# A change to a kernel

A Trainium2 kernel in Tile for eight cores. Each change is traced through the code before it is run; then its result is given, and at the end why.

## The inputs

From the reference program:

~~~python
kernel_name = 'mk_xattn_ffn_d1_seqx_r4_e2babb'
~~~

The reference program's inputs, by name, type and shape, before any split over the cores:

~~~text
x: bfloat16 [8, 512, 256]
ctx_1024: bfloat16 [8, 1601, 256]
L0_xattn_Wq: bfloat16 [256, 256]
L0_xattn_Wk: bfloat16 [256, 256]
L0_xattn_Wv: bfloat16 [256, 256]
L0_xattn_Wo: bfloat16 [256, 256]
L0_ffn_gate_w: bfloat16 [16, 256]
L0_ffn_Wg: bfloat16 [16, 512, 256]
L0_ffn_Wu: bfloat16 [16, 512, 256]
L0_ffn_Wd: bfloat16 [16, 256, 512]
L0_ffn_Ws_g: bfloat16 [512, 256]
L0_ffn_Ws_u: bfloat16 [512, 256]
L0_ffn_Ws_d: bfloat16 [256, 512]
~~~

## The kernel

This version passes the check below.

~~~python
import ml_dtypes
import numpy as np
import concourse.bass as bass
import concourse.tile as tile
from concourse import mybir
BF = mybir.dt.bfloat16
F16 = mybir.dt.float16
F32 = mybir.dt.float32
ALU = mybir.AluOpType
ACTF = mybir.ActivationFunctionType
AX = mybir.AxisListType
L, D, S, H, E, FF = 512, 256, 1601, 16, 16, 512
NS = 13
CAP = 64
CHS = [(0, 256), (256, 128), (384, 128)]
def input_shard_spec():
    ax = ("core_a", "core_b", "hbm")
    return {"x": (ax, None, None), "ctx_1024": (ax, None, None)}
def _consts(nc):
    p = np.arange(128)
    bf = np.zeros((128, 128 + 64 + 128 + 128), np.float32)
    bf[:, 0:128] = np.eye(128)
    bf[:, 128:192] = np.arange(1, 65)[None]
    bf[:, 192:320] = (p[:, None] <= p[None, :])
    bf[:, 320:448] = 1.0
    f = np.zeros((128, 128 + 8 + 32), np.float32)
    f[:, 0:128] = np.eye(128)
    f[:, 128] = np.where((p // 16) % 2 == 1, -1.0, 0.0)
    f[:, 136:168] = np.stack([p < 64, p >= 64], -1)[:, None, None, :].repeat(8, 1).repeat(2, 2).reshape(128, 32)
    return (nc.inline_tensor(bf.astype(ml_dtypes.bfloat16), name="cbf"),
            nc.inline_tensor(f, name="cf32"))
def kernel(tc, ins, outs):
    nc = tc.nc
    x, ctx = ins["x"], ins["ctx_1024"]
    out = outs[0]
    cbf_d, cf_d = _consts(nc)
    from contextlib import ExitStack
    es = ExitStack()
    with es:
        per = es.enter_context(tc.tile_pool(name="per", bufs=1))
        wk = es.enter_context(tc.tile_pool(name="wk", bufs=2))
        att_es = ExitStack()
        att = att_es.enter_context(tc.tile_pool(name="att", bufs=1))
        xr = per.tile([128, 4, D], BF, name="xr")
        nc.scalar.dma_start(out=xr[:], in_=x[0].rearrange("(t p) d -> p t d", p=128))
        cbf = per.tile([128, 448], BF, name="cbf")
        cf = per.tile([128, 168], F32, name="cf")
        mh = per.tile([128, 1], F32, name="mh")
        nc.gpsimd.memset(mh[:], -0.5)
        nc.gpsimd.dma_start(out=cf[:], in_=cf_d[:, :])
        nc.gpsimd.dma_start(out=cbf[:], in_=cbf_d[:, :])
        idb, iota1, tri, onesb = cbf[:, 0:128], cbf[:, 128:192], cbf[:, 192:320], cbf[:, 320:448]
        idf, mq, halfm = cf[:, 0:128], cf[:, 128:129], cf[:, 136:168]
        mhalf = mh[:]
        KC = [(0, 512), (512, 1024), (1024, 1536), (1536, S)]
        ctxT = [att.tile([128, 2, 512 if i < 3 else 80], BF, name=f"ctxT{i}") for i in range(4)]
        WkT = att.tile([128, 2, D], BF, name="WkT")
        WqT = att.tile([128, 2, D], BF, name="WqT")
        WvT = att.tile([128, 2, D], BF, name="WvT")
        gwT = per.tile([128, 2, E], BF, name="gwT")
        WsgT = per.tile([128, 2, FF], BF, name="WsgT")
        WsuT = per.tile([128, 2, FF], BF, name="WsuT")
        WsdT = per.tile([128, 4, D], BF, name="WsdT")
        wo_n = att.tile([128, 2, D], BF, name="wo_n")
        WgT = per.tile([128, 2, E * FF], BF, name="WgT")
        WuT = per.tile([128, 2, E * FF], BF, name="WuT")
        WdT = per.tile([128, 4, E * D], BF, name="WdT")
        tr = nc.sync.dma_start_transpose
        tr(out=WkT[:], in_=ins["L0_xattn_Wk"][:, :])
        nc.scalar.dma_start_transpose(out=WqT[:], in_=ins["L0_xattn_Wq"][:, :])
        tr(out=ctxT[0][:], in_=ctx[0, 0:512, :])
        nc.scalar.dma_start_transpose(out=WvT[:], in_=ins["L0_xattn_Wv"][:, :])
        tr(out=ctxT[1][:], in_=ctx[0, 512:1024, :])
        tr(out=ctxT[2][:], in_=ctx[0, 1024:1536, :])
        tr(out=ctxT[3][:, :, 0:64], in_=ctx[0, 1536:1600, :])
        with nc.allow_non_contiguous_dma(reason="one context row into columns"):
            nc.gpsimd.dma_start(out=ctxT[3][:, :, 64:65],
                                in_=ctx[0, 1600:1601, :].rearrange("o (k p) -> p k o", p=128))
        nc.gpsimd.dma_start(out=wo_n[:], in_=ins["L0_xattn_Wo"].rearrange("(k p) c -> p k c", p=128))
        tr(out=gwT[:], in_=ins["L0_ffn_gate_w"][:, :])
        tr(out=WsgT[:], in_=ins["L0_ffn_Ws_g"][:, :])
        tr(out=WsuT[:], in_=ins["L0_ffn_Ws_u"][:, :])
        tr(out=WsdT[:], in_=ins["L0_ffn_Ws_d"][:, :])
        Wgf = ins["L0_ffn_Wg"].rearrange("e f d -> (e f) d")
        Wuf = ins["L0_ffn_Wu"].rearrange("e f d -> (e f) d")
        Wdf = ins["L0_ffn_Wd"].rearrange("e d f -> (e d) f")
        for i in range(8):
            a, b = i * 2 * FF, (i + 1) * 2 * FF
            tr(out=WgT[:, :, a:b], in_=Wgf[a:b, :])
            tr(out=WuT[:, :, a:b], in_=Wuf[a:b, :])
            a, b = i * 2 * D, (i + 1) * 2 * D
            tr(out=WdT[:, :, a:b], in_=Wdf[a:b, :])
        vt = [att.tile([128, 2, H, 32], BF, name=f"vt{i}") for i in range(7)]
        x1 = [per.tile([128, D], F32, name=f"x1_{i}") for i in range(4)]
        hnb = per.tile([128, 4, D], BF, name="hnb")
        hTh = [per.tile([128, 2, 128], BF, name=f"hTh{i}") for i in range(4)]
        hTl = [att.tile([128, 2, 128], BF, name=f"hTl{i}") for i in range(4)]
        psm = per.tile([128, 4, E], F32, name="psm")
        pTa = att.tile([E, 384], F32, name="pTa")
        pTb = att.tile([E, 128], F32, name="pTb")
        topa = att.tile([E, 64], F32, name="topa")
        topb = att.tile([E, 64], F32, name="topb")
        wrk = [att.tile([E, 384], F32, name=f"wrk{i}") for i in range(2)]
        thr = per.tile([E, 1], F32, name="thr")
        WoTd = per.tile([128, 4, D], BF, name="WoTd")
        wod = att.tile([128, 2, 4, 128], BF, name="wod")
        ones_c = att.tile([128, 1], BF, name="ones_c")
        nc.gpsimd.memset(ones_c[:], 1.0)
        vsum = [att.tile([128, 1], F32, name=f"vsum{g}") for g in range(4)]
        def layernorm_stats(src, nt):
            st = wk.tile([128, nt, 6], F32, name="st", tag="st")
            mv = wk.tile([128, nt, 2], F32, name="mv", tag="mv")
            for t in range(nt):
                nc.vector.bn_stats(out=st[:, t, :], in_=src[:, t, :])
                nc.vector.bn_aggr(out=mv[:, t, :], in_=st[:, t, :])
            ve = wk.tile([128, nt], F32, name="ve", tag="ve")
            rs = wk.tile([128, nt], F32, name="rs", tag="rs")
            nc.vector.tensor_scalar(out=ve[:], in0=mv[:, :, 1], scalar1=1e-5, scalar2=None, op0=ALU.add)
            nc.gpsimd.tensor_tensor(out=rs[:], in0=ve[:], in1=mhalf.to_broadcast([128, nt]), op=ALU.pow)
            return mv, rs
        ET = mybir.EngineType
        ps_a = es.enter_context(tc.tile_pool(name="ps_a", bufs=2, space=bass.MemoryType.PSUM))
        ps_b = es.enter_context(tc.tile_pool(name="ps_b", bufs=1, space=bass.MemoryType.PSUM))
        ps_o = es.enter_context(tc.tile_pool(name="ps_o", bufs=1, space=bass.MemoryType.PSUM))
        ps_p = es.enter_context(tc.tile_pool(name="ps_p", bufs=1, space=bass.MemoryType.PSUM))
        rr = [0]
        def scbank(nm="sc"):
            rr[0] += 1
            if rr[0] % 3 == 0:
                return ps_b.tile([128, 2, 512], F32, name=nm, tag="scb")
            return ps_a.tile([128, 2, 512], F32, name=nm, tag="sca")
        with tc.tile_pool(name="pp", bufs=7) as pp, \
             tc.tile_pool(name="kq", bufs=1) as kq, \
             tc.tile_pool(name="oe", bufs=1) as oe, \
             tc.manual_schedule(engines={ET.PE, ET.Activation, ET.DVE}):
            WkD = [att.tile([128, 2, 4, 2, 16], BF, name=f"WkD{g}") for g in range(4)]
            WqD = [att.tile([128, 2, 4, 2, 16], BF, name=f"WqD{g}") for g in range(4)]
            def dup(dst, srcT, g, eng):
                for k in range(2):
                    v = srcT[:, k, 64 * g:64 * g + 64].rearrange("d (h c) -> d h c", c=16)
                    eng.tensor_copy(out=dst[g][:, k], in_=v.unsqueeze(2).to_broadcast([128, 4, 2, 16]))
            def pbank(big, nm):
                if big:
                    return scbank(nm)[:, 0, :]
                t = ps_p.tile([128, 512], F32, name=nm, tag="pp")
                return t[:, :]
            kts = {}
            qts = {}
            def kproj(g, ci, big=False, act=False):
                n = KC[ci][1] - KC[ci][0]
                ps = pbank(big, "kps")[:, 0:n]
                for k in range(2):
                    nc.tensor.matmul(ps, lhsT=WkD[g][:, k], rhs=ctxT[ci][:, k, 0:n], start=(k == 0), stop=(k == 1))
                kt = kq.tile([128, n], F16, name=f"kt{ci}", tag=f"kt{g}_{ci}")
                if act:
                    nc.scalar.copy(out=kt[:], in_=ps)
                else:
                    nc.vector.tensor_copy(out=kt[:], in_=ps)
                kts[g, ci] = kt
            xnT = [att.tile([128, 2, 2, ln], BF, name=f"xnT{c}") for c, (_, ln) in enumerate(CHS)]
            lnst = {}
            def ln1_s(c):
                a, ln = CHS[c]
                lnst[c] = layernorm_stats(xr[:, a // 128:(a + ln) // 128, :], ln // 128)
            def ln1_t(c, t, act=False):
                a, ln = CHS[c]
                mv, rs = lnst[c]
                xn = wk.tile([128, D], F32, name="xn", tag="xn")
                nc.vector.tensor_scalar(out=xn[:], in0=xr[:, a // 128 + t, :], scalar1=mv[:, t, 0:1],
                                        scalar2=rs[:, t:t + 1], op0=ALU.subtract, op1=ALU.mult)
                tp = pbank(act, "xtp")
                for k in range(2):
                    nc.tensor.transpose(tp[:, 128 * k:128 * k + 128], xn[:, 128 * k:128 * k + 128], idf)
                tv = tp[:, 0:256].rearrange("d (k t) -> d k t", k=2)
                sl = slice(t * 128, (t + 1) * 128)
                if act:
                    nc.scalar.copy(out=xnT[c][:, 0, :, sl], in_=tv)
                else:
                    nc.vector.tensor_copy(out=xnT[c][:, 0, :, sl], in_=tv)
                nc.vector.tensor_sub(out=xnT[c][:, 1, :, sl], in0=tv, in1=xnT[c][:, 0, :, sl])
            def qproj(g, c, big=False):
                n = CHS[c][1]
                ps = pbank(big, "qps")[:, 0:n]
                m = 0
                for k in range(2):
                    for hl in range(2):
                        nc.tensor.matmul(ps, lhsT=WqD[g][:, k], rhs=xnT[c][:, hl, k, :], start=(m == 0), stop=(m == 3))
                        m += 1
                hi = wk.tile([128, 256], F16, name="qhi", tag="qhi")
                nc.vector.tensor_copy(out=hi[:, 0:n], in_=ps)
                qt = kq.tile([128, n], F16, name="qt", tag=f"qt{g}_{c}")
                nc.vector.scalar_tensor_tensor(out=qt[:], in0=hi[:, 0:n], scalar=mq, in1=ps, op0=ALU.mult, op1=ALU.add)
                qts[g, c] = qt
            def vproj(i, big=False, act=False):
                ps = pbank(big, "vps")
                n = 128 if i < 6 else 65
                ng = 2 if i < 6 else 1
                for a in range(ng):
                    s = 2 * i + a
                    for k in range(2):
                        nc.tensor.matmul(ps[0:n, 256 * a:256 * a + 256],
                                         lhsT=ctxT[s // 4][:, k, (s % 4) * 128:(s % 4) * 128 + n], rhs=WvT[:, k, :],
                                         start=(k == 0), stop=(k == 1))
                psv = ps[0:n, 0:256 * ng].rearrange("s (a h c) -> s a h c", a=ng, h=H)
                if act:
                    nc.scalar.copy(out=vt[i][0:n, 0:ng, :, 0:16], in_=psv)
                else:
                    nc.vector.tensor_copy(out=vt[i][0:n, 0:ng, :, 0:16], in_=psv)
                nc.vector.tensor_sub(out=vt[i][0:n, 0:ng, :, 16:32], in0=psv, in1=vt[i][0:n, 0:ng, :, 0:16])
            def vs_item(g):
                ps = pbank(False, "vsps")
                for s in range(NS):
                    m = 128 if s < 12 else 65
                    nc.tensor.matmul(ps[:, 0:1], lhsT=vt[s // 2][0:m, s % 2, 4 * g:4 * g + 4, :], rhs=ones_c[0:m, :],
                                     start=(s == 0), stop=(s == 12))
                nc.vector.tensor_copy(out=vsum[g][:], in_=ps[:, 0:1])
            def prep_wo():
                for k in range(2):
                    src = wo_n[:, k, :].rearrange("o (g h c) -> o g h c", g=4, h=4)
                    dst = wod[:, k, :, :].rearrange("o g (h r c) -> o g h r c", h=4, r=2)
                    for r in range(2):
                        nc.gpsimd.tensor_copy(out=dst[:, :, :, r, :], in_=src)
            def wo_tr(g):
                t = ps_p.tile([128, 1024], BF, name="wotp", tag="pp")
                for k in range(2):
                    nc.tensor.transpose(t[:, 128 * k:128 * k + 128], wod[:, k, g, :], idb)
                nc.vector.tensor_scalar(out=WoTd[:, g, :], in0=t[:, 0:256], scalar1=0.5, scalar2=None, op0=ALU.mult)
            ohl = {}
            pend = []
            def units(c):
                ln = CHS[c][1]
                per_u = 512 // ln
                sl = list(range(NS - 1))
                gr = [sl[i:i + per_u] for i in range(0, NS - 1, per_u)] + [[NS - 1]]
                return [(g, c, ln, sp) for g in range(4) for sp in gr]
            ots = {}
            def issue_av():
                (g, c, ln, sp), pts = pend.pop(0)
                if (g, c) not in ots:
                    ots[g, c] = ps_o.tile([128, 512], F32, name="ot", tag="o")
                ot = ots[g, c]
                for ai, s in enumerate(sp):
                    m = 128 if s < 12 else 65
                    for j in range(4):
                        nc.tensor.matmul(ot[32 * j:32 * j + 32, 0:ln], lhsT=vt[s // 2][0:m, s % 2, 4 * g + j, :],
                                         rhs=pts[j // 2][0:m, j % 2, ai * ln:(ai + 1) * ln],
                                         start=(s == 0), stop=(s == 12), skip_group_check=True)
                if sp[-1] == 12:
                    oh = oe.tile([128, ln], BF, name=f"oh{g}", tag=f"oh{g}{ln}")
                    ol = oe.tile([128, ln], BF, name=f"ol{g}", tag=f"ol{g}{ln}")
                    nc.vector.tensor_scalar(out=oh[:], in0=ot[:, 0:ln], scalar1=vsum[g][:], scalar2=None, op0=ALU.add)
                    nc.vector.scalar_tensor_tensor(out=ol[:], in0=ot[:, 0:ln], scalar=vsum[g][:], in1=oh[:],
                                                   op0=ALU.add, op1=ALU.subtract)
                    ohl[g, c] = (oh, ol)
            def run_unit(u, items, lag):
                g, c, ln, sp = u
                m = 128 if sp[0] < 12 else 65
                ns = len(sp)
                qt = qts[g, c]
                pts = []
                for p2 in range(2):
                    sc = scbank()
                    for ai, s in enumerate(sp):
                        for hh in range(2):
                            j = 2 * p2 + hh
                            nc.tensor.matmul(sc[0:m, hh, ai * ln:(ai + 1) * ln],
                                             lhsT=kts[g, s // 4][32 * j:32 * j + 32, (s % 4) * 128:(s % 4) * 128 + m],
                                             rhs=qt[32 * j:32 * j + 32, :], start=True, stop=True,
                                             tile_position=(32 * j, 0))
                    pt = pp.tile([128, 2, 512], F16, name="pt", tag="pt")
                    nc.scalar.activation(out=pt[0:m, :, 0:ns * ln], in_=sc[0:m, :, 0:ns * ln], func=ACTF.Tanh, scale=0.125)
                    pts.append(pt)
                pend.append((u, pts))
                while len(pend) > lag:
                    issue_av()
                for fn in items:
                    fn()
            def post_a(c, t):
                a = CHS[c][0]
                ps = pbank(False, "x1ps")
                n = 0
                for g in range(4):
                    for src in ohl[g, c]:
                        nc.tensor.matmul(ps[:, 0:D], lhsT=src[:, t * 128:(t + 1) * 128],
                                         rhs=WoTd[:, g, :], start=(n == 0), stop=(n == 7))
                        n += 1
                tt = a // 128 + t
                nc.vector.tensor_add(out=x1[tt][:], in0=ps[:, 0:D], in1=xr[:, tt, :])
            hns = {}
            def post_n(tt):
                st = wk.tile([128, 6], F32, name="st2", tag="st2")
                mv = wk.tile([128, 2], F32, name="mv2", tag="mv2")
                nc.vector.bn_stats(out=st[:], in_=x1[tt][:])
                nc.vector.bn_aggr(out=mv[:], in_=st[:])
                ve = wk.tile([128, 1], F32, name="ve2", tag="ve2")
                rs = wk.tile([128, 1], F32, name="rs2", tag="rs2")
                nc.vector.tensor_scalar(out=ve[:], in0=mv[:, 1:2], scalar1=1e-5, scalar2=None, op0=ALU.add)
                nc.gpsimd.tensor_tensor(out=rs[:], in0=ve[:], in1=mhalf, op=ALU.pow)
                hns[tt] = (mv, rs)
            def post_h(tt):
                mv, rs = hns[tt]
                hn = wk.tile([128, D], F32, name="hn", tag="xn")
                nc.vector.tensor_scalar(out=hn[:], in0=x1[tt][:], scalar1=mv[:, 0:1],
                                        scalar2=rs[:], op0=ALU.subtract, op1=ALU.mult)
                nc.gpsimd.tensor_copy(out=hnb[:, tt, :], in_=hn[:])
                tp = pbank(False, "htp")
                for k in range(2):
                    nc.tensor.transpose(tp[:, 128 * k:128 * k + 128], hn[:, 128 * k:128 * k + 128], idf)
                tv = tp[:, 0:256].rearrange("d (k t) -> d k t", k=2)
                nc.vector.tensor_copy(out=hTh[tt][:], in_=tv)
                nc.vector.tensor_sub(out=hTl[tt][:], in0=tv, in1=hTh[tt][:])
            zs = {}
            def post_c1(tts):
                nt = len(tts)
                lgp = pbank(False, "lg")
                for i, tt in enumerate(tts):
                    n = 0
                    for k in range(2):
                        for src in (hTh[tt], hTl[tt]):
                            nc.tensor.matmul(lgp[:, i * E:(i + 1) * E], lhsT=src[:, k, :], rhs=gwT[:, k, :],
                                             start=(n == 0), stop=(n == 3))
                            n += 1
                lg = lgp[:, 0:nt * E].rearrange("p (t e) -> p t e", t=nt)
                z = wk.tile([128, nt, E], F32, name="z", tag=f"z{nt}")
                mx = wk.tile([128, nt], F32, name="mx", tag=f"mx{nt}")
                nc.vector.reduce_max(out=mx[:], in_=lg, axis=AX.X)
                nc.vector.tensor_sub(out=z[:], in0=lg, in1=mx[:].unsqueeze(2).to_broadcast([128, nt, E]))
                zs[tts[0]] = z
            def post_c2(tts):
                nt = len(tts)
                z = zs[tts[0]]
                sa = wk.tile([128, 2, nt, E], F32, name="sa", tag=f"sa{nt}")
                nc.scalar.activation(out=sa[:, 1], in_=z[:], func=ACTF.Sigmoid, scale=-1.0)
                nc.scalar.activation(out=sa[:, 0], in_=z[:], func=ACTF.Sigmoid)
                ri = wk.tile([128, nt, E], F32, name="ri", tag=f"ri{nt}")
                nc.vector.reciprocal(out=ri[:], in_=sa[:, 1])
                ee = wk.tile([128, nt, E], F32, name="ee", tag=f"ee{nt}")
                nc.vector.tensor_mul(out=ee[:], in0=sa[:, 0], in1=ri[:])
                s8 = wk.tile([128, nt, 16], F32, name="s8", tag=f"s8{nt}")
                nc.vector.tensor_add(out=s8[:, :, 0:8], in0=ee[:, :, 0:8], in1=ee[:, :, 8:16])
                for (o, n, d) in ((0, 4, 8), (8, 2, 12), (12, 1, 14)):
                    v = s8[:, :, o:o + 2 * n].rearrange("p t (n two) -> p t n two", two=2)
                    nc.vector.tensor_add(out=s8[:, :, d:d + n], in0=v[:, :, :, 0], in1=v[:, :, :, 1])
                nc.vector.reciprocal(out=s8[:, :, 15], in_=s8[:, :, 14])
                nc.vector.tensor_mul(out=psm[:, tts[0]:tts[0] + nt, :], in0=ee[:],
                                     in1=s8[:, :, 15:16].to_broadcast([128, nt, E]))
            def post_d(tts, dst, off):
                nt = len(tts)
                pt = pbank(False, "ptp")
                for i, tt in enumerate(tts):
                    nc.tensor.transpose(pt[0:E, 128 * i:128 * i + 128], psm[:, tt, :], idf)
                nc.vector.tensor_copy(out=dst[:, off:off + 128 * nt], in_=pt[0:E, 0:128 * nt])
            cur = {}
            def sort_round(r, src, n, top):
                c_ = src[:, 0:n] if r == 0 else cur["v"]
                nc.vector.max(out=top[:, 8 * r:8 * r + 8], in_=c_)
                if r < 7:
                    nx = wrk[r % 2][:, 0:n]
                    nc.vector.match_replace(out=nx, in_to_replace=top[:, 8 * r:8 * r + 8], in_values=c_, imm_value=-1.0)
                    cur["v"] = nx
            warm = att.tile([128, 512], BF, name="warm")
            nc.vector.memset(warm[:], 0.0)
            wps_ = pbank(True, "wrm")
            for _ in range(12):
                nc.tensor.matmul(wps_, lhsT=warm[:, 0:128], rhs=warm[:], start=True, stop=True)
            ln1_s(0)
            dup(WkD, WkT, 0, nc.vector)
            kproj(0, 0, True, True)
            ln1_t(0, 0, True)
            ln1_t(0, 1, True)
            dup(WqD, WqT, 0, nc.vector)
            vproj(0, True, True)
            kproj(0, 1, True, True)
            qproj(0, 0, True)
            vproj(1, True, True)
            for g in range(1, 4):
                dup(WkD, WkT, g, nc.gpsimd)
                dup(WqD, WqT, g, nc.gpsimd)
            prep_wo()
            P = lambda f, *a: (lambda: f(*a))
            V, K, Q, LS, LT, VS, WO = (lambda i: P(vproj, i)), (lambda g, ci: P(kproj, g, ci)), (lambda g, c: P(qproj, g, c)), \
                (lambda c: P(ln1_s, c)), (lambda c, t: P(ln1_t, c, t)), (lambda g: P(vs_item, g)), (lambda g: P(wo_tr, g))
            SR = lambda r: P(sort_round, r, pTa, 384, topa)
            plan = {
                0: [V(2), K(0, 2)], 1: [V(3)], 2: [V(4), K(0, 3)], 3: [V(5)], 4: [V(6)], 5: [K(1, 0)], 6: [Q(1, 0)],
                7: [VS(0), K(1, 1)], 9: [K(1, 2)], 10: [VS(1)], 11: [K(1, 3)], 12: [K(2, 0)], 13: [Q(2, 0)],
                14: [K(2, 1)], 15: [VS(2)], 16: [K(2, 2)], 17: [VS(3)], 18: [K(2, 3)], 19: [K(3, 0)], 20: [Q(3, 0)],
                21: [K(3, 1), LS(1)], 22: [K(3, 2)], 23: [LT(1, 0)], 24: [K(3, 3)], 25: [Q(0, 1)], 26: [Q(1, 1)],
                27: [WO(0)], 28: [WO(1)], 29: [WO(2)], 30: [Q(2, 1), WO(3)], 31: [Q(3, 1)],
                32: [P(post_a, 0, 0)], 33: [P(post_a, 0, 1), P(post_n, 0), P(post_n, 1)], 35: [P(post_h, 0)], 36: [P(post_h, 1)],
                38: [P(post_c1, (0, 1))], 39: [P(post_c2, (0, 1))], 41: [P(post_d, (0, 1), pTa, 0), LS(2)],
                42: [LT(2, 0)], 43: [Q(0, 2)], 44: [Q(1, 2)], 46: [P(post_a, 1, 0), P(post_n, 2)], 47: [Q(2, 2)],
                48: [P(post_h, 2)], 49: [Q(3, 2)], 50: [P(post_c1, (2,))], 51: [P(post_c2, (2,))],
                53: [P(post_d, (2,), pTa, 256)], 54: [SR(0), SR(1)], 55: [SR(2), SR(3)], 56: [SR(4), SR(5)], 57: [SR(6), SR(7)],
            }
            allu = [u for c in range(3) for u in units(c)]
            for i, u in enumerate(allu):
                run_unit(u, plan.get(i, []), 2 if i < len(allu) - 2 else 1)
            issue_av()
            acc = ps_b.tile([128, 2, 512], F32, name="acc", tag="scb")
            def sgu(t):
                w = ps_a.tile([128, 2, 512], F32, name="sgu", tag="sca")
                for i, wt in enumerate((WsgT, WsuT)):
                    for k in range(2):
                        nc.tensor.matmul(w[:, i, :], lhsT=hTh[t][:, k, :], rhs=wt[:, k, :], start=(k == 0), stop=(k == 1))
                return w
            def smid(w):
                gu = pp.tile([128, 2, 512], BF, name="sgu2", tag="pt")
                hh = pp.tile([128, 512], BF, name="shh", tag="pt")
                nc.scalar.activation(out=gu[:, 0, :], in_=w[:, 0, :], func=ACTF.Gelu)
                nc.scalar.copy(out=gu[:, 1, :], in_=w[:, 1, :])
                nc.gpsimd.tensor_tensor(out=hh[:], in0=gu[:, 1, :], in1=gu[:, 0, :], op=ALU.mult)
                return hh
            def str_(hh):
                hp = ps_o.tile([128, 4, 128], BF, name="shp", tag="o")
                for f in range(4):
                    nc.tensor.transpose(hp[:, f, :], hh[:, 128 * f:128 * f + 128], idb)
                hT = pp.tile([128, 4, 128], BF, name="shT", tag="pt")
                nc.scalar.copy(out=hT[:], in_=hp[:])
                return hT
            def sdn(t, hT):
                for f in range(4):
                    nc.tensor.matmul(acc[:, t // 2, (t % 2) * 256:(t % 2) * 256 + 256], lhsT=hT[:, f, :], rhs=WsdT[:, f, :],
                                     start=(f == 0 and t % 2 == 0), stop=False, skip_group_check=True)
            post_a(2, 0)
            w0 = sgu(0)
            post_n(3)
            post_h(3)
            w1 = sgu(1)
            post_c1((3,))
            post_c2((3,))
            post_d((3,), pTb, 0)
            for r in range(8):
                sort_round(r, pTb, 128, topb)
            h0 = smid(w0)
            h1 = smid(w1)
            t0_ = str_(h0)
            w2 = sgu(2)
            t1_ = str_(h1)
            w3 = sgu(3)
            sdn(0, t0_)
            h2 = smid(w2)
            sdn(1, t1_)
            t2_ = str_(h2)
            h3 = smid(w3)
            sdn(2, t2_)
            t3_ = str_(h3)
            sdn(3, t3_)
            mg = att.tile([E, 64], F32, name="mg")
            nc.vector.tensor_max(out=mg[:], in0=topa[:], in1=topb[:, ::-1])
            nc.vector.tensor_reduce(out=thr[:], in_=mg[:], axis=AX.X, op=ALU.min)
        att_es.close()
        ex = es.enter_context(tc.tile_pool(name="ex", bufs=1))
        ex2 = es.enter_context(tc.tile_pool(name="ex2", bufs=2))
        xtT = ex.tile([128, 2, E * CAP], BF, name="xtT")
        cmbT = [ex.tile([128, L], BF, name=f"cmbT{i}") for i in range(8)]
        wcol = ex.tile([128, 8], F32, name="wcol")
        mine = ex.tile([128, 4 * D], BF, name="mine")
        every = ex.tile([128, 8, 4 * D], BF, name="every")
        oneh = [[ex.tile([128, 8, CAP], BF, name=f"oneh{t}{hf}") for hf in range(2)] for t in range(4)]
        with tc.manual_schedule(engines={ET.PE, ET.Activation, ET.DVE}):
            psp = ex.tile([128, 4, 2, E], BF, name="psp")
            nc.gpsimd.tensor_copy(out=psp[:, :, 0, :], in_=psm[:])
            nc.gpsimd.tensor_sub(out=psp[:, :, 1, :], in0=psm[:], in1=psp[:, :, 0, :])
            thp = ps_p.tile([128, 512], F32, name="thp", tag="pp")
            nc.tensor.transpose(thp[:, 0:E], thr[:].to_broadcast([E, 128]), idf[0:E, 0:E])
            m2 = ex.tile([128, 4, 2, E], BF, name="m2")
            thb = thp[:, 0:E].unsqueeze(1).to_broadcast([128, 4, E])
            nc.vector.tensor_tensor(out=m2[:, :, 0, :], in0=psm[:], in1=thb, op=ALU.is_gt)
            nc.vector.tensor_tensor(out=m2[:, :, 1, :], in0=psm[:], in1=thb, op=ALU.is_equal)
            cps = ps_p.tile([128, 512], F32, name="cps", tag="pp")
            for t in range(4):
                o = cps[:, 32 * t:32 * t + 32]
                for t2 in range(t + 1):
                    nc.tensor.matmul(o, lhsT=(tri if t2 == t else onesb), rhs=m2[:, t2], start=(t2 == 0), stop=(t2 == t))
            for t in range(4):
                nc.tensor.matmul(cps[:, 128:144], lhsT=onesb, rhs=m2[:, t, 0, :], start=(t == 0), stop=(t == 3))
            ng = ex.tile([128, E], F32, name="ng")
            nc.vector.tensor_copy(out=ng[:], in_=cps[:, 128:144])
            cpv = cps[:, 0:128].rearrange("p (t a e) -> p t a e", t=4, a=2)
            s1 = ex.tile([128, 4, E], F32, name="s1")
            s2 = ex.tile([128, 4, E], F32, name="s2")
            slot = ex.tile([128, 4, E], BF, name="slot")
            nc.vector.tensor_add(out=s2[:], in0=cpv[:, :, 1, :], in1=ng[:].unsqueeze(1).to_broadcast([128, 4, E]))
            nc.vector.tensor_mul(out=s1[:], in0=cpv[:, :, 0, :], in1=m2[:, :, 0, :])
            nc.vector.tensor_mul(out=s2[:], in0=s2[:], in1=m2[:, :, 1, :])
            nc.vector.tensor_add(out=slot[:], in0=s1[:], in1=s2[:])
            def dispatch(hf):
                w = ps_a.tile([128, 2, 512], F32, name="xtp", tag="sca")
                for k in range(2):
                    for t in range(4):
                        nc.tensor.matmul(w[:, k, :], lhsT=hnb[:, t, 128 * k:128 * k + 128], rhs=oneh[t][hf][:],
                                         start=(t == 0), stop=(t == 3))
                    nc.scalar.copy(out=xtT[:, k, 512 * hf:512 * hf + 512], in_=w[:, k, :])
            for hf in range(2):
                for t in range(4):
                    nc.vector.tensor_tensor(out=oneh[t][hf][:], in0=iota1.unsqueeze(1).to_broadcast([128, 8, CAP]),
                                            in1=slot[:, t, 8 * hf:8 * hf + 8].unsqueeze(2).to_broadcast([128, 8, CAP]),
                                            op=ALU.is_equal)
            gus, hTs, ews = {}, {}, {}
            def GU(pr):
                w = ps_a.tile([128, 2, 512], F32, name="gu", tag="sca")
                for i, wt in enumerate((WgT, WuT)):
                    for k in range(2):
                        for b in range(2):
                            e = 2 * pr + b
                            nc.tensor.matmul(w[64 * b:64 * b + 64, i, :], lhsT=xtT[:, k, e * CAP:(e + 1) * CAP],
                                             rhs=wt[:, k, e * FF:(e + 1) * FF], start=(k == 0), stop=(k == 1), skip_group_check=True)
                ge = ex2.tile([128, 512], BF, name="ge", tag="ge")
                nc.scalar.activation(out=ge[:], in_=w[:, 0, :], func=ACTF.Gelu)
                hh = ex2.tile([128, 512], BF, name="hh", tag="hh")
                nc.vector.tensor_mul(out=hh[:], in0=w[:, 1, :], in1=ge[:])
                gus[pr] = hh
            def T(pr):
                hp = ps_o.tile([128, 4, 128], BF, name="hp", tag="o")
                for f in range(4):
                    nc.tensor.transpose(hp[:, f, :], gus[pr][:, 128 * f:128 * f + 128], idb)
                hT = ex2.tile([128, 4, 128], BF, name="hT", tag="hT")
                nc.vector.tensor_copy(out=hT[:], in_=hp[:])
                hTs[pr] = hT
            def CT(pr):
                cp = ps_o.tile([128, 4, 128], BF, name="cp", tag="o")
                for t in range(4):
                    nc.tensor.transpose(cp[:, t, :], oneh[t][pr // 4][:, 2 * (pr % 4):2 * (pr % 4) + 2, :], idb)
                nc.scalar.copy(out=cmbT[pr][:], in_=cp[:].rearrange("p a b -> p (a b)"))
            def DN(pr):
                eo = ps_p.tile([128, 512], F32, name="eo", tag="pp")
                for f in range(4):
                    for b in range(2):
                        e = 2 * pr + b
                        nc.tensor.matmul(eo[64 * b:64 * b + 64, 0:D], lhsT=hTs[pr][:, f, 64 * b:64 * b + 64],
                                         rhs=WdT[:, f, e * D:(e + 1) * D], start=(f == 0), stop=(f == 3), skip_group_check=True)
                ew = ex2.tile([128, D], BF, name="ew", tag="ew")
                nc.scalar.activation(out=ew[:], in_=eo[:, 0:D], func=ACTF.Copy, scale=wcol[:, pr:pr + 1])
                ews[pr] = ew
            def CB(pr):
                for t in range(4):
                    nc.tensor.matmul(acc[:, t // 2, (t % 2) * 256:(t % 2) * 256 + 256], lhsT=cmbT[pr][:, t * 128:(t + 1) * 128],
                                     rhs=ews[pr][:], start=False, stop=(pr == 7), skip_group_check=True)
            def WC():
                wps = ps_p.tile([128, 512], F32, name="wps", tag="pp")
                for pr in range(8):
                    for t in range(4):
                        o = 2 * (pr % 4)
                        nc.tensor.matmul(wps[:, 4 * pr:4 * pr + 4], lhsT=oneh[t][pr // 4][:, o:o + 2, :],
                                         rhs=psp[:, t, :, 2 * pr:2 * pr + 2], start=(t == 0), stop=(t == 3))
                wm = ex.tile([128, 8, 4], F32, name="wm")
                nc.vector.tensor_mul(out=wm[:], in0=wps[:, 0:32].rearrange("p (a b) -> p a b", b=4),
                                     in1=halfm.rearrange("p (a b) -> p a b", b=4))
                nc.vector.reduce_sum(out=wcol[:], in_=wm[:], axis=AX.X)
            dispatch(0)
            CT(0)
            GU(0)
            dispatch(1)
            WC()
            GU(1)
            for pr in range(8):
                T(pr)
                if pr < 6:
                    GU(pr + 2)
                DN(pr)
                if pr < 7:
                    CT(pr + 1)
                CB(pr)
            for t in range(4):
                nc.vector.tensor_add(out=mine[:, t * D:(t + 1) * D], in0=acc[:, t // 2, (t % 2) * 256:(t % 2) * 256 + 256], in1=x1[t][:])
        with tc.collective(replica_groups=[list(range(8))], shared_outs=[every[:]], sems=1) as cc:
            (recv,) = cc.sems
            cc.remote_dma_broadcast_einops(every[:], mine[:], remote_sem=recv, repeat="R p f -> S p R f")
            cc.wait_inc(recv, 16, acquire=[every[:]])
        ov = out.rearrange("b (t p) d -> p b t d", p=128)
        for r in range(8):
            (nc.sync if r % 2 == 0 else nc.scalar).dma_start(
                out=ov[:, r, :, :], in_=every[:, r, :].rearrange("p (t d) -> p t d", t=4))
~~~

## The check

Each version is built for the chip and then run in the instruction-level simulator with its race detector on. The run must end, and the outputs must be finite and agree with the reference within bounds. A version can fail by a data race, a semaphore race, a deadlock, NaN or inf, wrong values, a read of memory that it has not written, or a refusal by the build. The simulator fills memory that was never written with NaN and refuses most reads of bytes that still belong to an earlier tile. Tile gives a tile its slot at its first write; tiles of one tag take their slots in the order in which the code first writes them, while other ready work may be reordered; a deadlock over slots is found when the kernel is built.

## Change 1, to the kernel above

~~~diff
--- before.py
+++ after.py
@@ -42,13 +42,20 @@
         att_es = ExitStack()
         att = att_es.enter_context(tc.tile_pool(name="att", bufs=1))
         xr = per.tile([128, 4, D], BF, name="xr")
-        nc.scalar.dma_start(out=xr[:], in_=x[0].rearrange("(t p) d -> p t d", p=128))
+        xv = x[0].rearrange("(t p) d -> p t d", p=128)
+        nc.scalar.dma_start(out=xr[:, 0:2, :], in_=xv[:, 0:2, :])
+        nc.scalar.dma_start(out=xr[:, 2:4, :], in_=xv[:, 2:4, :])
         cbf = per.tile([128, 448], BF, name="cbf")
         cf = per.tile([128, 168], F32, name="cf")
         mh = per.tile([128, 1], F32, name="mh")
+        wn = {}
+        nc.gpsimd.dma_start(out=cbf[:], in_=cbf_d[:, :])
+        for nm in ("Wk", "Wq", "Wv"):
+            wn[nm] = att.tile([128, 2, D], BF, name=f"{nm}n")
+            nc.gpsimd.dma_start(out=wn[nm][:], in_=ins[f"L0_xattn_{nm}"].rearrange("(m p) d -> p m d", p=128))
+            if nm == "Wk":
+                nc.gpsimd.dma_start(out=cf[:], in_=cf_d[:, :])
         nc.gpsimd.memset(mh[:], -0.5)
-        nc.gpsimd.dma_start(out=cf[:], in_=cf_d[:, :])
-        nc.gpsimd.dma_start(out=cbf[:], in_=cbf_d[:, :])
         idb, iota1, tri, onesb = cbf[:, 0:128], cbf[:, 128:192], cbf[:, 192:320], cbf[:, 320:448]
         idf, mq, halfm = cf[:, 0:128], cf[:, 128:129], cf[:, 136:168]
         mhalf = mh[:]
@@ -66,17 +73,10 @@
         WuT = per.tile([128, 2, E * FF], BF, name="WuT")
         WdT = per.tile([128, 4, E * D], BF, name="WdT")
         tr = nc.sync.dma_start_transpose
-        tr(out=WkT[:], in_=ins["L0_xattn_Wk"][:, :])
-        nc.scalar.dma_start_transpose(out=WqT[:], in_=ins["L0_xattn_Wq"][:, :])
         tr(out=ctxT[0][:], in_=ctx[0, 0:512, :])
-        nc.scalar.dma_start_transpose(out=WvT[:], in_=ins["L0_xattn_Wv"][:, :])
         tr(out=ctxT[1][:], in_=ctx[0, 512:1024, :])
         tr(out=ctxT[2][:], in_=ctx[0, 1024:1536, :])
         tr(out=ctxT[3][:, :, 0:64], in_=ctx[0, 1536:1600, :])
-        with nc.allow_non_contiguous_dma(reason="one context row into columns"):
-            nc.gpsimd.dma_start(out=ctxT[3][:, :, 64:65],
-                                in_=ctx[0, 1600:1601, :].rearrange("o (k p) -> p k o", p=128))
-        nc.gpsimd.dma_start(out=wo_n[:], in_=ins["L0_xattn_Wo"].rearrange("(k p) c -> p k c", p=128))
         tr(out=gwT[:], in_=ins["L0_ffn_gate_w"][:, :])
         tr(out=WsgT[:], in_=ins["L0_ffn_Ws_g"][:, :])
         tr(out=WsuT[:], in_=ins["L0_ffn_Ws_u"][:, :])
@@ -132,7 +132,7 @@
         with tc.tile_pool(name="pp", bufs=7) as pp, \
              tc.tile_pool(name="kq", bufs=1) as kq, \
              tc.tile_pool(name="oe", bufs=1) as oe, \
-             tc.manual_schedule(engines={ET.PE, ET.Activation, ET.DVE}):
+             tc.manual_schedule(engines={ET.PE, ET.Activation, ET.DVE, ET.Pool}):
             WkD = [att.tile([128, 2, 4, 2, 16], BF, name=f"WkD{g}") for g in range(4)]
             WqD = [att.tile([128, 2, 4, 2, 16], BF, name=f"WqD{g}") for g in range(4)]
             def dup(dst, srcT, g, eng):
@@ -231,7 +231,7 @@
                 ln = CHS[c][1]
                 per_u = 512 // ln
                 sl = list(range(NS - 1))
-                gr = [sl[i:i + per_u] for i in range(0, NS - 1, per_u)] + [[NS - 1]]
+                gr = [sl[i:i + per_u] for i in range(0, NS - 1, per_u)]
                 return [(g, c, ln, sp) for g in range(4) for sp in gr]
             ots = {}
             def issue_av():
@@ -239,13 +239,12 @@
                 if (g, c) not in ots:
                     ots[g, c] = ps_o.tile([128, 512], F32, name="ot", tag="o")
                 ot = ots[g, c]
-                for ai, s in enumerate(sp):
+                for s, hp in pts:
                     m = 128 if s < 12 else 65
                     for j in range(4):
                         nc.tensor.matmul(ot[32 * j:32 * j + 32, 0:ln], lhsT=vt[s // 2][0:m, s % 2, 4 * g + j, :],
-                                         rhs=pts[j // 2][0:m, j % 2, ai * ln:(ai + 1) * ln],
-                                         start=(s == 0), stop=(s == 12), skip_group_check=True)
-                if sp[-1] == 12:
+                                         rhs=hp[j], start=(s == 0), stop=(s == 12), skip_group_check=True)
+                if sp[-1] == 11:
                     oh = oe.tile([128, ln], BF, name=f"oh{g}", tag=f"oh{g}{ln}")
                     ol = oe.tile([128, ln], BF, name=f"ol{g}", tag=f"ol{g}{ln}")
                     nc.vector.tensor_scalar(out=oh[:], in0=ot[:, 0:ln], scalar1=vsum[g][:], scalar2=None, op0=ALU.add)
@@ -254,22 +253,30 @@
                     ohl[g, c] = (oh, ol)
             def run_unit(u, items, lag):
                 g, c, ln, sp = u
-                m = 128 if sp[0] < 12 else 65
-                ns = len(sp)
                 qt = qts[g, c]
-                pts = []
+                sets = [sp] + ([[12]] if sp[-1] == 11 else [])
+                byh = {}
                 for p2 in range(2):
-                    sc = scbank()
-                    for ai, s in enumerate(sp):
-                        for hh in range(2):
-                            j = 2 * p2 + hh
-                            nc.tensor.matmul(sc[0:m, hh, ai * ln:(ai + 1) * ln],
-                                             lhsT=kts[g, s // 4][32 * j:32 * j + 32, (s % 4) * 128:(s % 4) * 128 + m],
-                                             rhs=qt[32 * j:32 * j + 32, :], start=True, stop=True,
-                                             tile_position=(32 * j, 0))
-                    pt = pp.tile([128, 2, 512], F16, name="pt", tag="pt")
-                    nc.scalar.activation(out=pt[0:m, :, 0:ns * ln], in_=sc[0:m, :, 0:ns * ln], func=ACTF.Tanh, scale=0.125)
-                    pts.append(pt)
+                    for ss in sets:
+                        m = 128 if ss[0] < 12 else 65
+                        ns = len(ss)
+                        sc = scbank()
+                        for ai, s in enumerate(ss):
+                            for hh in range(2):
+                                j = 2 * p2 + hh
+                                nc.tensor.matmul(sc[0:m, hh, ai * ln:(ai + 1) * ln],
+                                                 lhsT=kts[g, s // 4][32 * j:32 * j + 32, (s % 4) * 128:(s % 4) * 128 + m],
+                                                 rhs=qt[32 * j:32 * j + 32, :], start=True, stop=True,
+                                                 tile_position=(32 * j, 0))
+                        if m == 128:
+                            pt = pp.tile([128, 2, 512], F16, name="pt", tag="pt")
+                        else:
+                            pt = oe.tile([128, 2, ln], F16, name="ptt", tag=f"ptt{p2}{ln}")
+                        nc.scalar.activation(out=pt[0:m, :, 0:ns * ln], in_=sc[0:m, :, 0:ns * ln], func=ACTF.Tanh, scale=0.125)
+                        for ai, s in enumerate(ss):
+                            for hh in range(2):
+                                byh[s, 2 * p2 + hh] = pt[0:m, hh, ai * ln:(ai + 1) * ln]
+                pts = [(s, [byh[s, j] for j in range(4)]) for ss in sets for s in ss]
                 pend.append((u, pts))
                 while len(pend) > lag:
                     issue_av()
@@ -358,40 +365,58 @@
                     nx = wrk[r % 2][:, 0:n]
                     nc.vector.match_replace(out=nx, in_to_replace=top[:, 8 * r:8 * r + 8], in_values=c_, imm_value=-1.0)
                     cur["v"] = nx
+            def wtrans(nm, dst, dd):
+                tp = ps_a.tile([128, 2, 1024], BF, name="wtp", tag="sca") if rr[0] % 3 != 2 else ps_b.tile([128, 2, 1024], BF, name="wtp", tag="scb")
+                rr[0] += 1
+                tv = tp[:, 0, 0:512].rearrange("d (k c) -> d k c", k=2)
+                for k in range(2):
+                    for m in range(2):
+                        nc.tensor.transpose(tv[:, k, 128 * m:128 * m + 128], wn[nm][:, m, 128 * k:128 * k + 128], idb)
+                if dd is not None:
+                    for k in range(2):
+                        nc.vector.tensor_copy(out=dd[0][:, k], in_=tv[:, k, 0:64].rearrange("d (h c) -> d h c", c=16)
+                                              .unsqueeze(2).to_broadcast([128, 4, 2, 16]))
+                nc.scalar.copy(out=dst[:], in_=tv)
             warm = att.tile([128, 512], BF, name="warm")
             nc.vector.memset(warm[:], 0.0)
             wps_ = pbank(True, "wrm")
-            for _ in range(12):
+            for _ in range(6):
                 nc.tensor.matmul(wps_, lhsT=warm[:, 0:128], rhs=warm[:], start=True, stop=True)
             ln1_s(0)
-            dup(WkD, WkT, 0, nc.vector)
-            kproj(0, 0, True, True)
+            wtrans("Wk", WkT, WkD)
             ln1_t(0, 0, True)
             ln1_t(0, 1, True)
-            dup(WqD, WqT, 0, nc.vector)
+            wtrans("Wq", WqT, WqD)
+            kproj(0, 0, True, True)
+            qproj(0, 0, True)
+            wtrans("Wv", WvT, None)
+            kproj(0, 1, True, True)
             vproj(0, True, True)
-            kproj(0, 1, True, True)
-            qproj(0, 0, True)
+            kproj(0, 2, True, True)
+            kproj(0, 3, True, True)
             vproj(1, True, True)
             for g in range(1, 4):
                 dup(WkD, WkT, g, nc.gpsimd)
                 dup(WqD, WqT, g, nc.gpsimd)
+            with nc.allow_non_contiguous_dma(reason="one context row into columns"):
+                nc.gpsimd.dma_start(out=ctxT[3][:, :, 64:65],
+                                    in_=ctx[0, 1600:1601, :].rearrange("o (k p) -> p k o", p=128))
+            nc.gpsimd.dma_start(out=wo_n[:], in_=ins["L0_xattn_Wo"].rearrange("(k p) c -> p k c", p=128))
             prep_wo()
             P = lambda f, *a: (lambda: f(*a))
             V, K, Q, LS, LT, VS, WO = (lambda i: P(vproj, i)), (lambda g, ci: P(kproj, g, ci)), (lambda g, c: P(qproj, g, c)), \
                 (lambda c: P(ln1_s, c)), (lambda c, t: P(ln1_t, c, t)), (lambda g: P(vs_item, g)), (lambda g: P(wo_tr, g))
             SR = lambda r: P(sort_round, r, pTa, 384, topa)
             plan = {
-                0: [V(2), K(0, 2)], 1: [V(3)], 2: [V(4), K(0, 3)], 3: [V(5)], 4: [V(6)], 5: [K(1, 0)], 6: [Q(1, 0)],
-                7: [VS(0), K(1, 1)], 9: [K(1, 2)], 10: [VS(1)], 11: [K(1, 3)], 12: [K(2, 0)], 13: [Q(2, 0)],
-                14: [K(2, 1)], 15: [VS(2)], 16: [K(2, 2)], 17: [VS(3)], 18: [K(2, 3)], 19: [K(3, 0)], 20: [Q(3, 0)],
-                21: [K(3, 1), LS(1)], 22: [K(3, 2)], 23: [LT(1, 0)], 24: [K(3, 3)], 25: [Q(0, 1)], 26: [Q(1, 1)],
-                27: [WO(0)], 28: [WO(1)], 29: [WO(2)], 30: [Q(2, 1), WO(3)], 31: [Q(3, 1)],
-                32: [P(post_a, 0, 0)], 33: [P(post_a, 0, 1), P(post_n, 0), P(post_n, 1)], 35: [P(post_h, 0)], 36: [P(post_h, 1)],
-                38: [P(post_c1, (0, 1))], 39: [P(post_c2, (0, 1))], 41: [P(post_d, (0, 1), pTa, 0), LS(2)],
-                42: [LT(2, 0)], 43: [Q(0, 2)], 44: [Q(1, 2)], 46: [P(post_a, 1, 0), P(post_n, 2)], 47: [Q(2, 2)],
-                48: [P(post_h, 2)], 49: [Q(3, 2)], 50: [P(post_c1, (2,))], 51: [P(post_c2, (2,))],
-                53: [P(post_d, (2,), pTa, 256)], 54: [SR(0), SR(1)], 55: [SR(2), SR(3)], 56: [SR(4), SR(5)], 57: [SR(6), SR(7)],
+                0: [V(2)], 1: [V(3)], 2: [V(4)], 3: [V(5)], 4: [V(6), Q(1, 0)], 5: [K(1, 0), VS(0)],
+                6: [K(1, 1)], 7: [K(1, 2)], 8: [VS(1)], 9: [K(1, 3)], 10: [Q(2, 0)], 11: [K(2, 0)],
+                12: [K(2, 1), WO(0)], 13: [VS(2)], 14: [K(2, 2), WO(1)], 15: [K(2, 3)], 16: [Q(3, 0)], 17: [K(3, 0)],
+                18: [K(3, 1), WO(2)], 19: [VS(3)], 20: [K(3, 2), WO(3)], 21: [K(3, 3), LS(1)], 22: [LT(1, 0)], 23: [Q(0, 1)],
+                24: [Q(1, 1)], 25: [Q(2, 1)], 26: [P(post_a, 0, 0)], 27: [P(post_a, 0, 1), P(post_n, 0), P(post_n, 1)],
+                28: [Q(3, 1), LS(2)], 29: [P(post_h, 0)], 30: [P(post_h, 1)], 31: [LT(2, 0)], 32: [P(post_c1, (0, 1))],
+                33: [P(post_c2, (0, 1)), Q(0, 2)], 34: [Q(1, 2)], 35: [P(post_d, (0, 1), pTa, 0), Q(2, 2)],
+                36: [Q(3, 2)], 37: [P(post_a, 1, 0), P(post_n, 2)], 39: [P(post_h, 2)], 41: [P(post_c1, (2,))], 42: [P(post_c2, (2,))],
+                43: [P(post_d, (2,), pTa, 256)], 44: [SR(0), SR(1)], 45: [SR(2), SR(3)], 46: [SR(4), SR(5)], 47: [SR(6), SR(7)],
             }
             allu = [u for c in range(3) for u in units(c)]
             for i, u in enumerate(allu):
@@ -458,7 +483,7 @@
         mine = ex.tile([128, 4 * D], BF, name="mine")
         every = ex.tile([128, 8, 4 * D], BF, name="every")
         oneh = [[ex.tile([128, 8, CAP], BF, name=f"oneh{t}{hf}") for hf in range(2)] for t in range(4)]
-        with tc.manual_schedule(engines={ET.PE, ET.Activation, ET.DVE}):
+        with tc.manual_schedule(engines={ET.PE, ET.Activation, ET.DVE, ET.Pool}):
             psp = ex.tile([128, 4, 2, E], BF, name="psp")
             nc.gpsimd.tensor_copy(out=psp[:, :, 0, :], in_=psm[:])
             nc.gpsimd.tensor_sub(out=psp[:, :, 1, :], in0=psm[:], in1=psp[:, :, 0, :])
~~~

### Trace

1. Hunks in order.
 - `xr` load split into two `nc.scalar` DMAs. `cbf` loads first, then new att tiles `wn["Wk"/"Wq"/"Wv"]` [128,2,256] BF, `cf` after Wk, and the `mh` memset last.
 - The three weight transposes leave the DMA queues. The DMA into `ctxT[3][:, :, 64:65]` and the `wo_n` load leave this place.
 - `ET.Pool` joins the manual schedule (twice).
 - `units` drops the separate `[12]` unit. `issue_av` walks `(s, hp)` pairs, and `run_unit` makes extra scores for s=12 with tiles `ptt{p2}{ln}` in `oe`.
 - `wtrans` is new (PE transposes into tag sca or scb); warm matmuls go from 12 to 6. The prologue is reordered: `kproj(0, 2)` and `kproj(0, 3)` move into it, and the two removed DMAs reappear after it.
 - `plan` is renumbered.

2. `xr` halves: `xr[:, 0:2, :]` and `xr[:, 2:4, :]` cover all four row tiles. `ln1_s(0)` reads tiles 0 and 1, `LS(1)` tile 2, `LS(2)` tile 3. All bytes are written earlier in the code.

3. Constants and `mh`. `idb` is read first in `wtrans`, `idf` in `ln1_t`, `mhalf` in `ln1_s(0)`. Each has its writer above. A Pool memset after DMA issues on the same queue changes time only.

4. Who writes `WkT`, `WqT`, `WvT` now? `wn[nm]` holds `"(m p) d -> p m d"`, so `wn[nm][:, m, 128k:128k+128]` has rows 128m+p and columns d of half k. Its transpose into `tv[:, k, 128*m:128*m+128]` gives partition d, column row-index: the layout that the DMA transpose of W gave. `nc.scalar.copy(out=dst[:], in_=tv)` writes the whole [128,2,256]. For Wk and Wq, `dd[0][:, k]` takes columns 0:64 as `dup` with g=0 did. The later `dup` calls for g=1..3 read `WkT` and `WqT` after those copies. Layout and writers agree.

5. PSUM legality of `wtrans`. The tile is [128,2,1024] BF = 4096 B, two banks, the same as the F32 [128,2,512] tiles of those tags. `tv` uses 512 BF elements = 1024 B in the first bank. Each transpose writes 128 consecutive 2-byte elements, an even run at a 4-byte start, which the Trainium skill's PSUM page says lands at its own addresses. Vector and Scalar read bf16 from PSUM at element-aligned addresses; legal. The test `rr[0] % 3 != 2` followed by `rr[0] += 1` picks scb exactly where `scbank` would.

6. Space. Padded to 32 B per tile:
 - per: three expert weights 98304, the rest 20384, so 118688.
 - att: ctxT 6464, WkT/WqT/WvT 3072, wo_n 1024, vt 14336, hTl 2048, pTa and pTb 2048, topa and topb 512, wrk 3072, wod 2048, ones_c and vsum 160, WkD and WqD 4096, xnT 4096, warm 1024, mg 256, wn 3072: 47328.
 - pp 7×2048 = 14336. kq 4×3232 + 4096 = 17024. oe 6144 + 3072 = 9216. wk about 6080.
 The sum is 212672 against about 212,800. It fits, by about 150 B.

7. Units and the plan. Chunk 0: per_u = 2, six units per g, 24 in all. Chunks 1 and 2: per_u = 4, three per g, 12 each. Total 48, so plan keys 0 to 47 all run. Unit 6 (g=1) needs `qts[1,0]` and `kts[1,0]`: items 4 and 5. Unit 24 needs `qts[0,1]`: item 23. Unit 36 needs `qts[0,2]`: item 33. `post_a(0, 0)` at 26 needs unit 23's output, popped in unit 25. `vsum[0]` is traced at item 5, and unit 5's pop comes in unit 7. Consistent.

8. Is `ptt`, with one slot per tag, able to block? In chunk 1, unit 2 of a group sequence writes `ptt0128`; the next writer is unit 5. With lag 2, unit 2 is popped during unit 4, before unit 5's activation. In chunk 0 the gap is six units. At most three units' `pt` pairs are live, six of seven slots. No cycle is seen, and ots on tag "o" follow one another in order as before.

9. The moved context-row DMA. The writers of `ctxT[3]` are `tr(out=ctxT[3][:, :, 0:64], ...)`, above the loops, and `nc.gpsimd.dma_start(out=ctxT[3][:, :, 64:65], ...)`, now after the `dup` loop. Which readers precede the second? `kproj(0, 0)` and `kproj(0, 1)` read `ctxT[0]` and `ctxT[1]`; `vproj(0)` and `vproj(1)` read s = 0..3, `ctxT[0]`; `kproj(0, 2)` reads `ctxT[2]`.

10. `kproj(0, 3, True, True)`: `n = KC[ci][1] - KC[ci][0]` = 1601 − 1536 = 65. The matmul takes `rhs=ctxT[ci][:, k, 0:n]`, columns 0 to 64 inclusive, for k = 0 and 1. Column 64 has no writer at this point of the code; its only writer stands some lines below. Dependencies follow the traced order, so the later DMA is a write after this read and must wait for it, rather than the read waiting for the DMA. No schedule puts the row in first. Formerly the DMA stood before the schedule block, and `K(0, 3)` came at item 2.

11. Does anything else fill column 64? `ctxT[3]` is a bufs=1 tile under its own name, 80 columns per k, with no memset in the printed code. So the stationary `WkD[0]` meets bytes never written, and column 64 of `kt3` would be made from them. That column is used with m = 65 for s = 12 in unit 5, so the effect would also spread to every chunk. `vproj(6)` at item 4 stands after the DMA and is sound.

12. Pool order: pow, six dup pairs, two DMAs, `prep_wo`. The context DMA waits for `kproj(0, 3)` on PE, which depends only on the pow result, earlier Pool work and the sync transposes; no loop with Pool. `WO(0)` at item 12 follows `prep_wo`.

13. Weighing: space, slots, layout and order close. The certain fault is `kproj(0, 3)` reading column 64 of `ctxT[3]` ahead of its only write, on every schedule and before any output is compared. The forecast is a failure as a read of unwritten memory; its NaN fill showing up further on is the nearest alternative.

Verdict before the run: it reads memory that it has not written, or goes out of bounds (chance of passing: 3 in 100).

### Result

The version read memory that it had not written, or went out of bounds.

~~~text
concourse.bass_interp.WorkerFailure: Worker process crashed during simulation: 1 (exit code 1), 2 (exit code 1), 3 (exit code 1), 4 (exit code 1), 5 (exit code 1), 6 (exit code 1), 7 (exit code 1), 8 (exit code 1)
Worker 1 raised RuntimeError: Attempt to read data for sbuf tensor ctxT3_121 (id: 16) accessed memory that's partially uninitialized
(The other workers' errors are in this exception's `raised`, and on stderr.)
~~~

## Trying a fix

Step 10 found this fault: `ctxT3` in the message is `ctxT[3]`, partially uninitialized because `kproj(0, 3, True, True)` reads column 64 before its writer. The repair must put that write ahead of this read, its first reader, keeping the early projection; the `wo_n` load can stay late.

~~~diff
--- before.py
+++ after.py
@@ -394,4 +394,7 @@
             vproj(0, True, True)
             kproj(0, 2, True, True)
+            with nc.allow_non_contiguous_dma(reason="one context row into columns"):
+                nc.gpsimd.dma_start(out=ctxT[3][:, :, 64:65],
+                                    in_=ctx[0, 1600:1601, :].rearrange("o (k p) -> p k o", p=128))
             kproj(0, 3, True, True)
             vproj(1, True, True)
@@ -399,7 +402,4 @@
                 dup(WkD, WkT, g, nc.gpsimd)
                 dup(WqD, WqT, g, nc.gpsimd)
-            with nc.allow_non_contiguous_dma(reason="one context row into columns"):
-                nc.gpsimd.dma_start(out=ctxT[3][:, :, 64:65],
-                                    in_=ctx[0, 1600:1601, :].rearrange("o (k p) -> p k o", p=128))
             nc.gpsimd.dma_start(out=wo_n[:], in_=ins["L0_xattn_Wo"].rearrange("(k p) c -> p k c", p=128))
             prep_wo()
~~~

The matmul over 65 columns now depends on the transpose for columns 0 to 63 and the DMA for column 64. On Pool the DMA follows the `pow` and waits for no projection, so it adds no cycle; no tile or slot is added, and the spare bytes stay. The first fault could still hide one in the renumbered plan or the tail tiles, but the recounted units find every producer in time. Chance of passing: 90 in 100.

The patched version passed the check.

The run confirms that the read of `ctxT[3]` is now covered and shows no second fault; the version was not run on a chip. The patch cures the fault: `kproj(0, 3, True, True)` gets the real row and stays in the prologue. Given up is only the context-row DMA's place behind the `dup` calls on Pool; `wo_n` still loads late.

## Why change 1 failed

The rule is the check's: no read of unwritten bytes. Tile orders accesses as the code writes them, so a load traced below a read becomes a write that waits for it.

Before the change the DMA stood above the schedule block, and `K(0, 3)` came only as an item of unit 2.

The code shows harm on a chip too (not run): context row 1600's key for group 0 would be projected from leftover bytes and used in all three chunks.

The trace in hindsight. The forecast was right, and step 10 decided it.

Step 12 is false in "depends only on the pow result, earlier Pool work and the sync transposes". `WkD[0]` is now written by `nc.vector.tensor_copy(out=dd[0][:, k], ...)`, and earlier PE work also waits for Scalar copies. None of these waits for the context DMA, so its finding of no loop stands.

The space sum of 212672 B recounts correctly, and all eight workers reached simulation, so the build accepted the kernel. The patched version keeps the rest of the change, which settles the doubts over `ptt` slots, `wtrans` and the plan within the check.

To carry over. When a load moves down past calls that a prologue has also pulled forward, list the writer of each column range of a tile filled in pieces, and confirm that each range is written above its own first reader, computing the last partial block's width.
